# A change to a kernel

A Trainium2 kernel in raw Bass. Each change is traced through the code before it is run; then its result is given, and at the end why.

## The inputs

From the reference program:

~~~python
kernel_name = 'mk_gps_d4_gnn_r32_3acf6d'
~~~

The reference program's inputs, by name, type and shape:

~~~text
x: float32 [3125, 256]
src: int32 [50000]
dst: int32 [50000]
edge_weight: float32 [50000]
node_vec: float32 [3125]
L0_gnn_weight: float32 [256, 256]
L0_gnn_bias: float32 [256]
L0_mix_Wq: float32 [256, 256]
L0_mix_bq: float32 [256]
L0_mix_Wk: float32 [256, 256]
L0_mix_bk: float32 [256]
L0_mix_Wv: float32 [256, 256]
L0_mix_bv: float32 [256]
L0_mix_Wo: float32 [256, 256]
L0_mix_bo: float32 [256]
L0_mix_W1: float32 [256, 1024]
L0_mix_b1: float32 [1024]
L0_mix_W2: float32 [1024, 256]
L0_mix_b2: float32 [256]
L0_mix_ln1_g: float32 [256]
L0_mix_ln1_b: float32 [256]
L0_mix_ln2_g: float32 [256]
L0_mix_ln2_b: float32 [256]
L0_ffn_Wr: float32 [256, 8]
L0_ffn_br: float32 [8]
L0_ffn_W1: float32 [8, 256, 256]
L0_ffn_b1: float32 [8, 256]
L0_ffn_g1: float32 [8, 256]
L0_ffn_be1: float32 [8, 256]
L0_ffn_m1: float32 [8, 256]
L0_ffn_v1: float32 [8, 256]
L0_ffn_W2: float32 [8, 256, 256]
L0_ffn_b2: float32 [8, 256]
L0_ffn_g2: float32 [8, 256]
L0_ffn_be2: float32 [8, 256]
L0_ffn_m2: float32 [8, 256]
L0_ffn_v2: float32 [8, 256]
L0_ffn_Wo: float32 [8, 256, 256]
L0_ffn_bo: float32 [8, 256]
L1_gnn_W1: float32 [512, 256]
L1_gnn_a_src1: float32 [1, 4, 128]
L1_gnn_a_dst1: float32 [1, 4, 128]
L1_gnn_b1: float32 [512]
L1_gnn_W2: float32 [256, 512]
L1_gnn_a_src2: float32 [1, 1, 256]
L1_gnn_a_dst2: float32 [1, 1, 256]
L1_gnn_b2: float32 [256]
L1_mix_kln_weight: float32 [8, 1, 32]
L1_mix_kln_bias: float32 [8, 1, 32]
L1_mix_vln_weight: float32 [8, 1, 32]
L1_mix_vln_bias: float32 [8, 1, 32]
L1_ffn_Wr: float32 [256, 8]
L1_ffn_W1s: float32 [256, 1024]
L1_ffn_b1s: float32 [1024]
L1_ffn_W2s: float32 [1024, 256]
L1_ffn_b2s: float32 [256]
L1_ffn_W1p: float32 [8, 256, 1024]
L1_ffn_b1p: float32 [8, 1024]
L1_ffn_W2p: float32 [8, 1024, 256]
L1_ffn_b2p: float32 [8, 256]
L2_gnn_W1: float32 [256, 256]
L2_gnn_a_src1: float32 [4, 64]
L2_gnn_a_dst1: float32 [4, 64]
L2_gnn_b1: float32 [256]
L2_gnn_W2: float32 [256, 256]
L2_gnn_a_src2: float32 [1, 256]
L2_gnn_a_dst2: float32 [1, 256]
L2_gnn_b2: float32 [256]
L2_mix_t: float32 [4]
L2_mix_w_qkv: float32 [256, 384]
L2_mix_mem_kv: float32 [2, 4, 32, 4]
L2_mix_w_out: float32 [128, 256]
L2_mix_b_out: float32 [256]
L2_mix_g_out: float32 [256]
L2_mix_g_pre: float32 [256]
L2_ffn_attention_mask: float32 [8, 1, 1, 128]
L2_ffn_wr: float32 [256, 1]
L2_ffn_br: float32 [1]
L2_ffn_w1: float32 [256, 1024]
L2_ffn_b1: float32 [1024]
L2_ffn_w2: float32 [1024, 256]
L2_ffn_b2: float32 [256]
L3_gnn_gat_w: float32 [256, 256]
L3_gnn_gat_a_src: float32 [4, 64]
L3_gnn_gat_a_tgt: float32 [4, 64]
L3_gnn_gat_b: float32 [256]
L3_gnn_ln_local_g: float32 [256]
L3_gnn_ln_local_b: float32 [256]
L3_gnn_ln_global_g: float32 [256]
L3_gnn_ln_global_b: float32 [256]
L3_gnn_ln2_g: float32 [256]
L3_gnn_ln2_b: float32 [256]
L3_gnn_in_proj_w: float32 [512, 256]
L3_gnn_conv_w: float32 [256, 4]
L3_gnn_conv_b: float32 [256]
L3_gnn_x_proj_w: float32 [48, 256]
L3_gnn_dt_proj_w: float32 [256, 16]
L3_gnn_dt_proj_b: float32 [256]
L3_gnn_A_log: float32 [256, 16]
L3_gnn_D_param: float32 [256]
L3_gnn_out_proj_w: float32 [256, 256]
L3_gnn_wl: float32 [256, 256]
L3_gnn_wg: float32 [256, 256]
L3_gnn_ff1_w: float32 [512, 256]
L3_gnn_ff1_b: float32 [512]
L3_gnn_ff2_w: float32 [256, 512]
L3_gnn_ff2_b: float32 [256]
L3_mix_Wq: float32 [256, 256]
L3_mix_Wk: float32 [256, 256]
L3_mix_Wv: float32 [256, 256]
L3_mix_Wm: float32 [256, 256]
L3_mix_W1: float32 [512, 512]
L3_mix_W2: float32 [512, 256]
L3_mix_g1: float32 [256]
L3_mix_b1: float32 [256]
L3_mix_g2: float32 [256]
L3_mix_b2: float32 [256]
L3_ffn_gate_w: float32 [256, 8]
L3_ffn_gate_b: float32 [8]
L3_ffn_w1: float32 [8, 256, 1024]
L3_ffn_b1: float32 [8, 1024]
L3_ffn_w2: float32 [8, 1024, 256]
L3_ffn_b2: float32 [8, 256]
~~~

## The kernel

This version passes the check below. Parts that the changes do not touch are left out, as marked.

~~~python
from contextlib import ExitStack
import concourse.bass as bass
from concourse import mybir
from concourse.alu_op_type import AluOpType as ALU
F32 = mybir.dt.float32
BF16 = mybir.dt.bfloat16
I32 = mybir.dt.int32
ACT = mybir.ActivationFunctionType
AX = mybir.AxisListType
ts = bass.ts
N = 3125
E = 50000
D = 256
KD = D // 128
P = 125
T = N // P
U = 5
CW = 448
NCH = 7
NC = NCH * CW
FE = -(-E // 128)
F = -(-FE // 4) * 4
# ... lines 23 to 28 stand in the diff
TT = ET // CT
NEG = -1e30
BLOCKS = 8
VECTORS = ["L0_mix_ln1_g", "L0_mix_ln1_b", "L0_mix_ln2_g", "L0_mix_ln2_b", "L0_mix_bq", "L0_mix_bo", "L2_mix_g_pre",
           "L2_mix_g_out", "L2_mix_b_out", "L3_gnn_ln_global_g", "L3_gnn_ln_global_b", "L3_gnn_ln_local_g",
           "L3_gnn_ln_local_b", "L3_gnn_ln2_g", "L3_gnn_ln2_b", "L3_gnn_dt_proj_b", "L3_gnn_conv_b", "L3_gnn_D_param",
           "L3_mix_g1", "L3_mix_b1", "L3_mix_g2", "L3_mix_b2"]
SMALL = {"L0_mix_b1": 8, "L0_mix_b2": 2, "L1_ffn_b1s": 8, "L1_ffn_b2s": 2, "L2_ffn_b1": 8, "L2_ffn_b2": 2, "L3_gnn_ff1_b": 4,
         "L3_gnn_ff2_b": 2}
BN = ["b1", "g1", "be1", "m1", "v1", "b2", "g2", "be2", "m2", "v2", "bo"]
SMALL.update({"L0_ffn_" + x: 16 for x in BN})
class Stage:
    count = 0
    def __init__(self, nc):
        self.nc = nc
        self.mem = ExitStack()
        self.sems = []
        Stage.count += 1
        self.n = Stage.count
    def sb(self, name, shape, dt=F32):
        return self.mem.enter_context(self.nc.sbuf_tensor(f"{name}_{self.n}", shape, dt))
    def sem(self, name):
        s = self.nc.alloc_semaphore(f"{name}_{self.n}")
        self.sems.append(s)
        return s
    def __enter__(self):
        return self
    def __exit__(self, *exc):
        if exc[0] is None and self.sems:
            self.nc.clear_and_free_semaphores(self.sems)
            self.nc.all_engine_barrier()
        self.mem.close()
class Chain:
    def __init__(self, eng, sem, base=0):
        self.eng, self.sem, self.base, self.n = eng, sem, base, 0
    def __call__(self, ins):
        self.n += 1
        ins.then_inc(self.sem, 1)
        self.eng.wait_ge(self.sem, self.base + self.n)
def blocks(v, n=128):
    return v.rearrange("(m p) -> p m", p=n)
def over(ap, n):
    return bass.AP(ap.tensor, ap.offset, [[0, n]] + [list(d) for d in ap.ap])
def norm_cols(nc, G, src, dst, gain=None, shift=None, add=None, unbounded=False):
    C = dst if add is None else src
    with Stage(nc) as s:
        xs, sqs = [[s.sb(f"{x}{j}", [128, CW]) for j in range(2)] for x in ("xs", "sqs")]
        sq = [s.sb(f"sq{j}", [128, KD, CW]) for j in range(2)]
        root = s.sb("root", [128, NC])
        halves, mean_done, cen_done, sq_done, sq_sums, var_done, ln_done, root_done, steps = [
            s.sem(x) for x in ("halves", "mean", "cen", "sq", "sq_sums", "var", "ln", "root", "steps")]
# ... lines 80 to 159 left out
def rms_cols(nc, G, src, dst, gain, add=None):
    with Stage(nc) as s:
# ... lines 162 to 167 left out
        with nc.Block() as block:
# ... lines 169 to 197 left out
            def _(v):
                c = Chain(v, steps)
                for i in range(NCH):
# ... lines 201 to 204 left out
                    to = dst if add is None else tmp
# ... lines 206 to 214 left out
def dense_cols(nc, G, src, kc, w, mo, out, bias=None, func=ACT.Identity, add=None, kp=128, mp=128):
    NB = min(mo, 4)
    with Stage(nc) as s:
        W = s.sb("W", [kp, kc, mo * mp])
        B = bias if bias is not None else s.sb("B", [mp, mo])
        loaded, mm_done, out_done, zeroed = [s.sem(x) for x in ("loaded", "mm", "out", "zeroed")]
        with nc.Block() as block:
# ... lines 222 to 225 left out
            def _(pe):
                pe.wait_ge(loaded, 16)
                for i in range(NCH):
                    for m in range(mo):
                        pe.wait_ge(out_done, i * mo + m + 1)
                        for k in range(kc):
                            mm = pe.matmul(G.PS[0:mp, m % NB, 0:CW], W[:, k, ts(m, mp)], src[:, k, ts(i, CW)],
                                           start=(k == 0), stop=(k == kc - 1))
                        mm.then_inc(mm_done, 1)
            def evacuate(eng, one):
                eng.sem_inc(out_done, NB)
# ... lines 237 to 243 left out
            if add is not None:
                @block.vector
                def _(v):
                    evacuate(v, lambda i, m: v.scalar_tensor_tensor(
                        out=out[:, m, ts(i, CW)], in0=G.PS[0:mp, m % NB, 0:CW], scalar=B[:, m:m + 1],
                        in1=add[:, m, ts(i, CW)], op0=ALU.add, op1=ALU.add))
            else:
                @block.scalar
                def _(act):
                    evacuate(act, lambda i, m: act.activation(
                        out[:, m, ts(i, CW)], G.PS[0:mp, m % NB, 0:CW], func, bias=B[:, m:m + 1]))
def project_rows(nc, G, src, kc, parts, M, dst, bias=(), kp=128, mul=None, store=None):
    with Stage(nc) as s:
        W = s.sb("W", [kp, kc, M])
        B = s.sb("B", [P, M]) if bias else None
        loaded, mm_done, out_done, stored = [s.sem(x) for x in ("loaded", "mm", "out", "stored")]
        n_loads = 16 * (len(parts) + len(bias))
        with nc.Block() as block:
# ... lines 262 to 285 left out
            def _(v):
                v.sem_inc(out_done, U)
                v.wait_ge(loaded, n_loads)
                for i in range(T // U):
                    for u in range(U):
                        t = i * U + u
                        v.wait_ge(mm_done, U + t + 1)
                        to = dst[:, ts(t, 1), :].rearrange("p a m -> p (a m)")
                        if bias:
                            ins = v.tensor_tensor(to, G.PS[0:P, u, 0:M], B[:, :], ALU.add)
                        elif mul is not None:
                            ins = v.tensor_scalar(to, G.PS[0:P, u, 0:M], mul[:, ts(t, 1)], None, ALU.mult)
                        else:
                            ins = v.tensor_copy(to, G.PS[0:P, u, 0:M])
                        ins.then_inc(out_done, 1)
def rows_to_cols(nc, G, rows, M, dst, add=False):
    mo = M // 128
    with Stage(nc) as s:
        turned, out_done = [s.sem(x) for x in ("turned", "out")]
        with nc.Block() as block:
            @block.tensor
            def _(pe):
                pe.sem_inc(turned, U)
                for i in range(T // U):
                    for u in range(U):
                        pe.wait_ge(out_done, i * U + u + 1)
                        for m in range(mo):
                            mm = pe.transpose(G.PS[:, u, m * P:(m + 1) * P], rows[:, i * U + u, ts(m, 128)], G.ident[0:P, 0:P])
# ... lines 314 to 329 left out
def elu_to_cols(nc, G, rows, M, dst):
    mo = M // 128
    with Stage(nc) as s:
# ... lines 333 to 335 left out
        with nc.Block() as block:
            @block.tensor
            def _(pe):
                for t in range(T):
# ... lines 340 to 342 left out
                    for m in range(mo):
                        mm = pe.transpose(PS[:, t % 6, m * P:(m + 1) * P], rows[:, t, ts(m, 128)], G.ident[0:P, 0:P])
# ... lines 345 to 413 left out
def ffn(nc, G, src, kc, w1, b1, w2, b2, F, func, out, base=None, chunks=range(NCH), weights=None, load=True, beside=Idle(), late=False):
    MH = F // 128
    with Stage(nc) as s:
# ... lines 417 to 419 left out
        Y = s.sb("Y", [128, KD, CW])
        up_done, h_done, down_done, y_done, out_done = [s.sem(x) for x in ("up", "h", "down", "y", "out")]
        with nc.Block() as block:
# ... lines 423 to 475 left out
            def _(v):
# ... lines 477 to 479 left out
                for i, c in enumerate(chunks):
                    if not late:
                        v.wait_ge(down_done, 4 + (i + 1) * MH)
                        for o in range(KD):
                            to = Y[:, o, :] if base is not False else out[:, o, ts(c, CW)]
                            ins = v.tensor_scalar(to, G.PS[:, 4 + o, 0:CW], b2[:, o:o + 1], None, ALU.add)
# ... lines 486 to 530 left out
def finish(nc, G, src, out):
    with Stage(nc) as s:
        rows = s.sb("rows", [P, T, D])
        by_row = src[:, :, 0:N].rearrange("p m (q t) -> p m q t", t=T)
        stored, turned, out_done = [s.sem(x) for x in ("stored", "turned", "out")]
        def store(eng, j):
            for i in range(j, T // U, 2):
                eng.wait_ge(out_done, (i + 1) * U)
                eng.dma_start(out.rearrange("(p t) d -> p t d", t=T)[:, i * U:(i + 1) * U, :],
                              rows[:, i * U:(i + 1) * U, :]).then_inc(stored, 16)
        with nc.Block() as block:
            @block.sync
            def _(sp):
                store(sp, 0)
                sp.wait_ge(stored, 16 * (T // U))
            @block.scalar
            def _(act):
                store(act, 1)
                act.wait_ge(stored, 16 * (T // U))
            @block.tensor
            def _(pe):
                for t in range(T):
                    if t >= 6:
                        pe.wait_ge(out_done, t - 5)
                    for m in range(KD):
                        mm = pe.transpose(G.PS[0:P, t % 6, ts(m, 128)], by_row[:, m, :, t], G.ident[:, :])
                    mm.then_inc(turned, 1)
            @block.vector
            def _(v):
                for t in range(T):
                    v.wait_ge(turned, t + 1)
                    v.tensor_copy(rows[:, t, :], G.PS[0:P, t % 6, 0:D]).then_inc(out_done, 1)
def cols_to_rows(nc, G, src, rows, kb=KD):
    with Stage(nc) as s:
        turned, out_done = [s.sem(x) for x in ("turned", "out")]
        with nc.Block() as block:
# ... lines 567 to 576 left out
            def _(v):
                v.sem_inc(out_done, U)
                for i in range(T // U):
                    for u in range(U):
                        t = i * U + u
                        v.wait_ge(turned, U + t + 1)
                        v.tensor_copy(rows[:, ts(t, 1), :].rearrange("p a m -> p (a m)"),
# ... lines 584 to 692 left out
class Spread(Idle):
    def __init__(self, G, s, put, top, far):
        self.G, self.put, self.top, self.far = G, put, top, far
        self.rows = s.sb("token_rows", [P, T, D])
# ... lines 697 to 705 left out
    def vector_first(self, v):
        for t in range(T):
            v.wait_ge(self.turned, t + 1)
            v.tensor_copy(self.rows[:, t, :], self.G.PS[0:P, 6 + t % 2, 0:D]).then_inc(self.copied, 1)
    def gpsimd(self, pool):
        for t in range(T):
            pool.wait_ge(self.copied, t + 1)
            for a in range(self.top):
                pool.indirect_dma_start(self.far[:, :], bass.IndirectOffsetOnAxis(ap=self.put[:, t, a:a + 1], axis=0),
                                        self.rows[:, t, :], None).then_inc(self.moved, 16)
# ... lines 716 to 752 left out
def experts_ffn(nc, G, w1, b1, w2, b2, F, func, n, S, NT, tile_expert):
    MH, RB = F // 128, S // 128
    with Stage(nc) as s:
# ... lines 756 to 758 left out
        H, Y = s.sb("H", [128, MH, S]), [s.sb(f"Y{j}", [128, RB, D]) for j in range(2)]
# ... lines 760 to 764 left out
        rows = lambda of, t: of[ts(t, S), :].rearrange("(a p) d -> p a d", p=128)
        expert = lambda eng, t: t if tile_expert is None else eng.value_load(tile_expert[0:1, ts(t, 1)], min_val=0, max_val=n - 1)
        with nc.Block() as block:
            @block.sync
            def _(sp):
                sp.sem_inc(freed, 2)
                for i in range(NT // 2):
                    for j in range(2):
# ... lines 773 to 775 left out
                        sp.dma_start(X[j][:, :, :], rows(G.slots, t)).then_inc(loaded[j], 16)
# ... lines 777 to 846 left out
            def _(pool):
                for i in range(NT // 2):
                    for j in range(2):
                        t = i * 2 + j
                        pool.wait_ge(y_done, 2 + (t + 1) * RB)
                        pool.dma_start(rows(G.results, t), Y[j][:, :, :]).then_inc(stored[j], 16)
# ... lines 853 to 867 left out
def routed_ffn(nc, G, I, wr, br, experts, n, top, func, S, shared=None):
# ... lines 869 to 893 left out
def bn_ffn(nc, G, I, out, n_exp=8):
    names = ["W1", "W2", "Wo"]
    w = [I["L0_ffn_" + x] for x in names]
    with Stage(nc) as s:
# ... lines 898 to 904 left out
        Y = s.sb("Y", [128, KD, CW])
# ... lines 906 to 981 left out
                    c(v.tensor_tensor(SH[:, l, :], SH[:, l, :], a("be"), ALU.add))
# ... lines 983 to 1004 left out
class Ranking(Idle):
# ... lines 1006 to 1037 left out
    def vector_first(self, v):
# ... lines 1039 to 1041 left out
        self.finish(v)
# ... lines 1043 to 1046 left out
    def finish(self, v):
        c, part = self.c, self.part
        c(v.tensor_tensor(part[:, 0:2, :], part[:, 0:2, :], part[:, 2:4, :], ALU.add))
        c(v.tensor_tensor(self.dst[:, :], part[:, 0, :], part[:, 1, :], ALU.add))
# ... lines 1051 to 1080 left out
def top_k_ffn(nc, G, I):
    kept = N // 2 - 1
    with Stage(nc) as s:
# ... lines 1084 to 1089 left out
        Y = s.sb("Y", [128, KD, NC])
# ... lines 1091 to 1120 left out
def outer_sums(nc, G, Kr, Vr, dst, ksum=None, kb=KD, extra=None, scale=1.0):
    with Stage(nc) as s:
        Z = s.sb("Z", [P, 128])
        S = s.sb("S", [128, kb])
# ... lines 1125 to 1209 left out
def key_value_sums(nc, G, wk, wv, bk, bv, kv, ksum):
    V0, RS = D, 4
    with Stage(nc) as s:
        W = s.sb("W", [128, KD, 2 * D])
        B = s.sb("B", [P, 2 * D]) if bk is not None else None
        R = [s.sb(f"R{j}", [P, D + 2 * 129]) for j in range(RS)]
        low = [s.sb(f"low{j}", [P, D]) for j in range(RS)]
        S = s.sb("S", [128, KD])
# ... lines 1218 to 1222 left out
        with nc.Block() as block:
# ... lines 1224 to 1259 left out
            def _(v):
# ... lines 1261 to 1275 left out
                def finish(t):
                    r = R[t % RS]
                    v.wait_ge(exp_done, t + 1)
                    v.wait_ge(moved, t + 1)
                    v.scalar_tensor_tensor(out=r[:, 0:D], in0=r[:, 0:D], scalar=0.0, in1=low[t % RS][:, :],
                                           op0=ALU.max, op1=ALU.add).then_inc(key_done, 1)
# ... lines 1282 to 1284 left out
                for t in range(T):
                    evacuate(t)
                    if t >= 1:
                        finish(t - 1)
                finish(T - 1)
# ... lines 1290 to 1352 left out
        attend_cols(nc, G, G.xn, kv, None, o, add=G.xn)
        add_cols(nc, flat3(G.xT), flat3(o))
def mix2(nc, G, I):
    p = lambda n: I["L2_mix_" + n]
    HID = 128
    with Stage(nc) as s:
# ... lines 1359 to 1362 left out
        with Stage(nc) as s2:
            R = s2.sb("R", [P, T, 3 * HID])
            sums = s2.sb("sums", [128, 1, 128])
# ... lines 1366 to 1417 left out
            outer_sums(nc, G, R[:, :, HID:2 * HID], R[:, :, 2 * HID:3 * HID], ctxm, sums, kb=1,
                       extra=(mem[:, 0, :], mem[:, 1, :]))
            def divide(c, v):
                c(v.tensor_reduce(part[:, :], sums[:, 0, :], AX.X, ALU.max))
# ... lines 1422 to 1440 left out
        copy_cols(nc, cat[:, 0:2, :], G.xn[:, :, :])
        ffn(nc, G, cat, 4, p("W1"), G.zero, p("W2"), G.zero, 512, ACT.Relu, q, base=False)
        norm_cols(nc, G, q, G.xT, gain=G.vec("L3_mix_g2"), shift=G.vec("L3_mix_b2"), add=G.xT)
        add_cols(nc, flat3(G.xT), flat3(G.xn))
class ScoreWeights:
    def __init__(self, G, I, s):
        p = lambda n: I[n]
        flat3a, flat2a = lambda n: p(n).rearrange("a h c -> (a h c)"), lambda n: p(n).rearrange("h c -> (h c)")
        self.G = G
        self.layers = [(p("L1_gnn_W1"), 2, 512, 4, flat3a("L1_gnn_a_src1"), flat3a("L1_gnn_a_dst1")),
                       (p("L1_gnn_W2"), 4, D, 1, flat3a("L1_gnn_a_src2"), flat3a("L1_gnn_a_dst2")),
                       (p("L2_gnn_W1_T"), 2, D, 4, flat2a("L2_gnn_a_src1"), flat2a("L2_gnn_a_dst1")),
                       (p("L2_gnn_W2_T"), 2, D, 1, flat2a("L2_gnn_a_src2"), flat2a("L2_gnn_a_dst2")),
                       (p("L3_gnn_gat_w"), 2, D, 4, flat2a("L3_gnn_gat_a_src"), flat2a("L3_gnn_gat_a_tgt"))]
        self.A = [s.sb(f"A{i}", [128, W // 128, 2 * H]) for i, (_, _, W, H, _, _) in enumerate(self.layers)]
        self.Wt = [s.sb(f"Wt{i}", [128, W // 128, kc * 128]) for i, (_, kc, W, _, _, _) in enumerate(self.layers)]
        self.O = [s.sb(f"O{i}", [128, kc, 2 * H]) for i, (_, kc, _, H, _, _) in enumerate(self.layers)]
        self.zeroed, self.mm_done, self.copied, self.stored = [s.sem("score_" + x) for x in ("zeroed", "mm", "copied", "stored")]
        self.loaded = [s.sem(f"score_loaded{i}") for i in range(len(self.layers))]
    def gpsimd(self, pool):
        for a in self.A:
            pool.memset(a[:, :, :], 0.0).then_inc(self.zeroed, 1)
    def load(self, act):
        for i, (wt, _, W, H, a_src, a_dst) in enumerate(self.layers):
            act.dma_start(self.Wt[i][:, :, :], wt.rearrange("(c p) k -> p c k", p=128)).then_inc(self.loaded[i], 16)
            act.wait_ge(self.zeroed, i + 1)
            m = min(W // H, 128)
            for j, a in enumerate((a_src, a_dst)):
                for r in range(0, W, m):
                    h, p0 = r // (W // H), r % 128
                    act.dma_start(self.A[i][p0:p0 + m, r // 128, j * H + h:j * H + h + 1],
                                  a[r:r + m].rearrange("(p a) -> p a", a=1)).then_inc(self.loaded[i], 16)
    def tensor(self, pe):
        for i, (_, kc, W, H, _, _) in enumerate(self.layers):
            pe.wait_ge(self.loaded[i], 16 * (1 + 2 * (W // min(W // H, 128))))
            for k in range(kc):
                for c in range(W // 128):
                    mm = pe.matmul(self.G.PS[:, 3, i * 32 + k * 2 * H:i * 32 + (k + 1) * 2 * H], self.Wt[i][:, c, ts(k, 128)], self.A[i][:, c, :],
                                   start=(c == 0), stop=(c == W // 128 - 1))
            mm.then_inc(self.mm_done, 1)
    def vector(self, v):
        for i, (_, kc, _, H, _, _) in enumerate(self.layers):
            v.wait_ge(self.mm_done, len(self.layers))
            v.tensor_copy(self.O[i][:, :, :], self.G.PS[:, 3, i * 32:i * 32 + kc * 2 * H].rearrange("p (k h) -> p k h", k=kc)).then_inc(self.copied, 1)
    def sync(self, sp):
        for i, (_, kc, _, H, _, _) in enumerate(self.layers):
            sp.wait_ge(self.copied, i + 1)
            sp.dma_start(self.G.wa[i].rearrange("(k p) h -> p k h", p=128), self.O[i][:, :, :]).then_inc(self.stored, 16)
        sp.wait_ge(self.stored, 16 * len(self.layers))
class Scatter(Idle):
    def __init__(self, G, s, later):
        self.G, self.now = G, FE - later
# ... lines 1493 to 1498 stand in the diff
        for f in range(self.now, FE):
            self.send(pool, f)
    def sync(self, sp):
        sp.wait_ge(self.scattered, 16 * FE)
        sp.dma_start(self.G.edges[:, :, :], self.G.sorted[0:ET * 128, :].rearrange("(p j) w -> p j w", p=128)).then_inc(self.fetched, 16)
        sp.wait_ge(self.fetched, 16)
def sort_edges(nc, G, I, scatter):
    MAGIC = 12582912.0
    NBATCH, NQ, GB = F // FB, F // 4, FB // 4
    with Stage(nc) as s:
        raw, val = s.sb("raw", [128, 2, 4, 128], I32), s.sb("val", [128, 2, 4, 128])
        col, hi, lo = [s.sb(x, [128, 2, F]) for x in ("col", "hi", "lo")]
        rows, fill = scatter.rows, s.sb("fill", [128, ET, 4], I32)
        oh = [s.sb(f"oh{j}", [128, FB, P], BF16) for j in range(2)]
        oh_hi, src_hi = s.sb("oh_hi", [128, F, T], BF16), [s.sb(f"src_hi{j}", [128, FB, T], BF16) for j in range(2)]
        dst_lo, src_lo = [s.sb(x, [128, 2, 4, P], BF16) for x in ("dst_lo", "src_lo")]
        ohT = [s.sb(f"ohT{j}", [P, 4, 128]) for j in range(2)]
        cnt = s.sb("cnt", [P, 3, 5, T])
        tot, ends, base_b = [s.sb(x, [128, T]) for x in ("tot", "ends", "base_b")]
        tot_i = s.sb("tot_i", [128, T], I32)
        batch_i, batch_no, bucket_f = s.sb("batch_i", [1, NG], I32), s.sb("batch_no", [1, NG]), s.sb("bucket_f", [1, NG])
        ranks, base, place = [s.sb(x, [128, F]) for x in ("ranks", "base", "place")]
        place_i, tile_i = scatter.place, s.sb("tile_i", [128, FB], I32)
        low_f, tile_f = s.sb("low_f", [128, FB]), s.sb("tile_f", [128, FB])
        near, lo_b = [s.sb(f"near{j}", [128, 512]) for j in range(4)], s.sb("lo_b", [128, 2, F], BF16)
        near_got, row_stored = [s.sem(f"near{j}") for j in range(4)], s.sem("row_stored")
        junk, junk2 = s.sb("junk", [128, 4, 128]), s.sb("junk2", [128, 4, T])
        late = s.sb("late", [128, 2])
        spare_i, spare, bad, none = s.sb("spare_i", [P, T], I32), s.sb("spare", [P, T]), s.sb("bad", [P, T]), s.sb("none", [P, T])
        start0 = s.sb("start0", [P, T])
        low_i = s.sb("low_i", [P, T], I32)
        made, loaded, filled, turned, steps, hot, tallied, deg, summed = [s.sem(x) for x in (
            "made", "loaded", "filled", "turned", "steps", "hot", "tallied", "deg", "summed")]
        hotT_mm, hotT_out, cnt_made, ranked, looked, based, dst_hot, src_hot, counted, src_done, placed = [s.sem(x) for x in (
            "hotT_mm", "hotT_out", "cnt_made", "ranked", "looked", "based", "dst_hot", "src_hot", "counted", "src_done",
            "placed")]
        src_hi_made, place_steps = s.sem("src_hi_made"), s.sem("place_steps")
        chosen = s.sem("chosen")
        vectors, cleared, nothing_made = [s.sem(x) for x in ("vectors", "cleared", "nothing")]
        nothing = s.sb("nothing", [128, 4 * D])
        scores = ScoreWeights(G, I, s)
        PS = G.PS
        with nc.Block() as block:
            @block.sync
            def _(sp):
                sp.wait_ge(made, 1)
                for j, name in enumerate(("src", "dst")):
                    whole = 128 * 128 * 3
                    sp.dma_start(raw[:, j, 0:3, :], I[name][0:whole].rearrange("(g r p) -> r g p", r=128, p=128)).then_inc(loaded, 16)
                    sp.dma_start(raw[0:6, j, 3, :], I[name][whole:whole + 768].rearrange("(r p) -> r p", p=128)).then_inc(loaded, 16)
                    sp.dma_start(raw[6:7, j, 3, 0:E - whole - 768],
                                 I[name][whole + 768:E].rearrange("(r p) -> r p", r=1)).then_inc(loaded, 16)
                sp.wait_ge(steps, 1)
                whole = 128 * 128 * 3
                sp.dma_start(G.dst_row[0:whole].rearrange("(g r p) -> r g p", r=128, p=128), val[:, 1, 0:3, :]).then_inc(row_stored, 16)
                sp.dma_start(G.dst_row[whole:F * 128].rearrange("(r p) -> r p", p=128), val[0:F - 384, 1, 3, :]).then_inc(row_stored, 16)
                sp.dma_start(G.noise[:, :], I["node_vec"].rearrange("(t p) -> p t", p=P)).then_inc(vectors, 16)
# ... lines 1556 to 1657 left out
            def _(v):
# ... lines 1659 to 1671 left out
                for k in range(NBATCH):
# ... lines 1673 to 1676 left out
                    if k == 0:
                        c(v.memset(rows[:, :, :], 0))
                        c(v.tensor_copy(rows[:, :, 0], col[:, 0, :]))
                        c(v.tensor_copy(rows[:, :, 1:2].bitcast(F32).rearrange("p f a -> p (f a)"), col[:, 1, :]))
                        c(v.tensor_copy(rows[:, :, 2:3].bitcast(F32).rearrange("p f a -> p (f a)"), lo[:, 1, :]))
# ... lines 1682 to 1776 left out
def edge_views(nc, G):
    MAGIC = 12582912.0
    with Stage(nc) as s:
# ... lines 1780 to 1790 left out
        with nc.Block() as block:
            @block.vector
            def _(v):
# ... lines 1794 to 1820 left out
                for to, at in ((G.in_first, 0), (G.in_last, 127)):
                    c(v.tensor_tensor(eq[:, :, :], dstT[:, :, :], dstT[:, :, at:at + 1].to_broadcast([TT, CT, 128]), ALU.is_equal))
                    c(v.tensor_scalar(to[:, :, :], eq[:, :, :], -1.0, -NEG, ALU.add, ALU.mult))
# ... lines 1824 to 1875 left out
def edge_weights(nc, G, AL, H, TW, loops, everywhere, sums, spare=None):
# ... lines 1877 to 1879 left out
    with Stage(nc) as s:
# ... lines 1881 to 1888 left out
        Z, B = [s.sb(x, [TT, CT, H, 128]) for x in ("Z", "B")]
# ... lines 1890 to 1896 left out
        split, hot, gathered, taken, summed, steps, dmoved, dgot, dload, zturned, tail, ready, rows_done, exp_done, back, out = [
            s.sem(x) for x in ("split", "hot", "gathered", "taken", "summed", "steps", "dmoved", "dgot", "dload", "zturned", "tail",
                               "ready", "rows", "exp", "back", "out")]
# ... lines 1900 to 1905 left out
        with nc.Block() as block:
            @block.gpsimd
            def _(pool):
# ... lines 1909 to 1918 left out
                if sums:
                    for g in range(sums.slots):
                        sums.gather(pool, g)
            @block.sync
            def _(sp):
                def rows(k):
# ... lines 1925 to 1934 left out
                rows(0)
                rows(1)
                for k in range(NQ // 2):
                    if k + 2 < NQ // 2:
                        rows(k + 2)
# ... lines 1940 to 2072 left out
                    v.wait_ge(rows_done, 1)
                    c(v.tensor_reduce(top[:, :], PS[0:1, 0, 0:TT], AX.X, ALU.max))
                    v.sem_inc(ready, 1)
                    v.wait_ge(rows_done, 2)
                    c(v.tensor_copy(wide[:, :], PS[0:TT, 1, 0:1]))
                    v.tensor_scalar(flat(Z), flat(Z), wide[:, :], None, ALU.subtract).then_inc(tail, 1)
                    return
                v.sem_inc(ready, 1)
                c(v.memset(rowI[:, :, :], NEG))
                v.wait_ge(rows_done, 1)
                c(v.tensor_tensor_scan(rowF[:, 0, :], G.gates[0:H, 0, :], PS[0:H, 0, 0:ET], NEG, ALU.add, ALU.max))
                c(v.tensor_tensor_scan(rowF[:, 1, ::-1], G.gates[0:H, 1, ::-1], PS[0:H, 1, 0:ET][:, ::-1], NEG, ALU.add, ALU.max))
                c(v.tensor_tensor(rowI[:, 0, 1:ET], rowF[:, 0, 0:ET - 1], G.cont[0:H, 1:ET], ALU.add))
                c(v.tensor_tensor(rowI[:, 1, 0:ET - 1], rowF[:, 1, 1:ET], G.cont[0:H, 1:ET], ALU.add))
                v.sem_inc(ready, 1)
                v.wait_ge(rows_done, 2)
                c(v.tensor_copy(sc[:, :, :, :], PS[0:TT, 2, 0:2 * CT * H].rearrange("p (a c h) -> p a c h", a=2, c=CT)))
                for j, mask in enumerate((G.in_first, G.in_last)):
                    for g in range(CT):
                        for h in range(H):
                            ins = v.scalar_tensor_tensor(out=B[:, g, h, :], in0=mask[:, g, :], scalar=sc[:, j, g, h:h + 1],
                                                         in1=B[:, g, h, :], op0=ALU.add, op1=ALU.max)
                    c(ins)
                if loops:
                    c(v.tensor_tensor(flat(Z), flat(Z), flat(B), ALU.subtract))
                    for g in range(CT):
                        ins = v.tensor_tensor(B[:, g, :, :], B[:, g, :, :], G.ends_run[:, g, :].unsqueeze(1).to_broadcast([TT, H, 128]),
                                              ALU.mult)
                    ins.then_inc(tail, 1)
                else:
                    v.tensor_tensor(flat(Z), flat(Z), flat(B), ALU.subtract).then_inc(tail, 1)
class EdgeSums:
    def __init__(self, G, s, table, W, H, TW, acc, slots, room=None, bank=0, banks=None, split=None, clock=True):
        self.G, self.table, self.W, self.H, self.TW, self.acc, self.slots = G, table, W, H, TW, acc, slots
        self.HT = TW.shape[2] if H else 0
        self.WH = W + self.HT
        self.wide = self.WH > 512
        self.bank, self.clock = bank, clock and not self.wide
        self.banks = banks or (3 if self.wide else 5)
        self.C = W // H if H else W
        self.split = split or (0 if H <= 1 else H // 2)
        if room is None:
            self.R = s.sb("R", [128, slots, self.WH])
        else:
            self.R = room[:, 0:slots * self.WH].rearrange("p (u w) -> p u w", u=slots)
        self.hot = [s.sb(f"hot{j}", [128, TB, P]) for j in range(HB)]
        self.got = [s.sem(f"got{j}") for j in range(slots)]
        self.summed, self.put, self.hot_done, self.tails, self.low, self.high = [s.sem("edge_" + x) for x in (
            "summed", "put", "hot", "tails", "low", "high")]
    def gather(self, pool, g):
# ... lines 2123 to 2128 stand in the diff
        eng.wait_ge(self.got[g % self.slots], 16 * (g // self.slots + 1))
    def scalar(self, act, g):
        if not self.H:
            return
        u, C = g % self.slots, self.C
        self.landed(act, g)
        for h in range(self.split, self.H):
            ins = act.activation(self.R[:, u, h * C:(h + 1) * C], self.R[:, u, h * C:(h + 1) * C], ACT.Copy, scale=self.TW[:, g, h:h + 1])
        ins.then_inc(self.high, 1)
    def one_hots(self, v, b):
        if b >= HB:
            v.wait_ge(self.summed, (b - HB + 1) * TB)
        v.tensor_tensor(self.hot[b % HB][:, :, :], self.G.iota[:, :].unsqueeze(1).to_broadcast([128, TB, P]),
                        self.G.edges[:, b * TB:(b + 1) * TB, 2:3].bitcast(F32).to_broadcast([128, TB, P]),
                        ALU.is_equal).then_inc(self.hot_done, 1)
    def scale(self, v, b):
        if not self.H:
            return
        g, n = b * TB, self.split
        u = g % self.slots
        if g >= self.slots:
            v.wait_ge(self.summed, g + TB - self.slots)
        v.tensor_copy(self.R[:, u:u + TB, self.W:self.WH], self.TW[:, g:g + TB, :]).then_inc(self.tails, 1)
        if n:
            for j in range(TB):
                self.landed(v, g + j)
            r = self.R[:, u:u + TB, 0:n * self.C].rearrange("p t (h c) -> p t h c", h=n)
            v.tensor_tensor(r, r, self.TW[:, g:g + TB, 0:n].unsqueeze(3).to_broadcast([128, TB, n, self.C]), ALU.mult).then_inc(self.low, 1)
    def targets(self, nc, b):
        _, blocks_of = nc.values_load_multi_w_load_instructions(
            self.G.bucket[0:1, ts(b, TB)], engines=[mybir.EngineType.DVE], min_val=0, max_val=T - 1,
            skip_runtime_bounds_check_because="a count of at most T - 1 comparisons that hold")
        return blocks_of
    def add(self, v, g, b):
        k = g % self.banks
        v.wait_ge(self.summed, g + 1)
        if g:
            v.wait_ge(self.put, g)
        to = self.acc[:, ts(b, 1), 0:self.WH].rearrange("p a w -> p (a w)")
        if self.wide:
            to = to.rearrange("p (a w) -> p a w", a=2)
            v.tensor_tensor(to, to, self.G.PS[0:P, 2 * k:2 * k + 2, 0:self.WH // 2], ALU.add).then_inc(self.put, 1)
        else:
            v.tensor_tensor(to, to, self.G.PS[0:P, self.bank + k, 0:self.WH], ALU.add).then_inc(self.put, 1)
    def tensor(self, pe, g):
        u, k, half, b = g % self.slots, g % self.banks, self.WH // 2, g // TB
        hot = self.hot[b % HB][:, g % TB, :]
        pe.wait_ge(self.hot_done, b + 1)
        if self.H:
            pe.wait_ge(self.tails, b + 1)
# ... lines 2179 to 2181 left out
        if not self.H:
            self.landed(pe, g)
# ... lines 2184 to 2195 left out
def aggregate(nc, G, sums, early=0, own=None, ranking=None):
    NB = ET // TB
    with Stage(nc) as s:
        own_here = s.sem("own")
        with nc.Block() as block:
            @block.sync
            def _(sp):
                if ranking:
                    ranking.sync(sp)
                if own is not None:
                    sp.dma_start(own[:, :, :], sums.table.rearrange("(t p) d -> p t d", p=P)).then_inc(own_here, 16)
                    sp.wait_ge(own_here, 16)
            @block.gpsimd
            def _(pool):
                for g in range(early, ET):
                    sums.gather(pool, g)
            @block.scalar
            def _(act):
                for g in range(ET):
                    sums.scalar(act, g)
            @block.vector
            def _(v):
                if ranking:
                    ranking.start(v)
                sums.one_hots(v, 0)
                sums.one_hots(v, 1)
                to = sums.targets(nc, 0)
                sums.scale(v, 0)
                for b in range(NB):
                    if b + 2 < NB:
                        sums.one_hots(v, b + 2)
                    if b + 1 < NB:
                        to_next = sums.targets(nc, b + 1)
                        sums.scale(v, b + 1)
                    for j in range(TB):
                        sums.add(v, b * TB + j, to[j])
                    to = to_next
                    if ranking and b >= 8 and b % 3 == 0 and (b - 8) // 3 < T:
                        ranking.step(v, (b - 8) // 3)
                if ranking:
                    ranking.finish(v)
            @block.tensor
            def _(pe):
                if ranking:
                    ranking.tensor(pe)
                for _ in range(0 if sums.wide else 16):
                    keep_clock(pe, G)
                for g in range(ET):
                    sums.tensor(pe, g)
def table_rows(nc, G, src, kc, w, W, table, wa=None, H=0, AL=None, mul=None, acc=None, park=()):
    pair = W + 2 * H > 512
    NB = 4 if pair else 6
    with Stage(nc) as s:
        Wt = s.sb("Wt", [128, kc, W + 2 * H])
        B = [s.sb(f"B{j}", [P, U, W]) for j in range(2)]
# ... lines 2251 to 2259 left out
        with nc.Block() as block:
            @block.sync
            def _(sp):
# ... lines 2263 to 2265 left out
                for to, of in park:
                    sp.dma_start(to, of).then_inc(parked, 16)
# ... lines 2268 to 2278 left out
            def _(pe):
                pe.wait_ge(loaded, n_loads)
                for t in range(T):
                    b = t % NB
                    if t >= NB:
                        pe.wait_ge(out_done, t - NB + 1)
                        if H:
                            pe.wait_ge(scores, t - NB + 1)
# ... lines 2287 to 2295 left out
            def _(v):
                for t in range(T):
                    b, i = t % NB, t // U
                    to = B[i % 2][:, t % U, :]
# ... lines 2300 to 2306 left out
                    if mul is not None:
                        v.tensor_scalar(to, ps, mul[:, t:t + 1], None, ALU.mult).then_inc(out_done, 1)
                    else:
                        v.tensor_copy(to, ps).then_inc(out_done, 1)
def gat(nc, G, layer, src, kc, w, W, H, bias, acc, slots, loops=False, eps=0.0, everywhere=False, room=None, spare=None):
    C, HT = W // H, H * (1 + loops)
    table = G.table[0:N * W].rearrange("(n w) -> n w", w=W)
    with Stage(nc) as s:
        AL, TW = s.sb("AL", [P, T, 2 * H]), s.sb("TW", [128, ET, HT])
# ... lines 2316 to 2318 left out
        sums = early or EdgeSums(G, s, table, W, H, TW, acc, slots)
# ... lines 2320 to 2322 left out
        aggregate(nc, G, sums, slots if early else 0, own)
# ... lines 2324 to 2373 left out
def gnn0(nc, G, I):
    table = G.table[0:N * D].rearrange("(n w) -> n w", w=D)
    with Stage(nc) as s:
# ... lines 2377 to 2381 left out
        ranking, sums = Ranking(G, s, key, place), EdgeSums(G, s, table, D, 0, None, acc, 24)
# ... lines 2383 to 2395 left out
        aggregate(nc, G, sums, ranking=ranking)
# ... lines 2397 to 2408 left out
        rows_to_cols(nc, G, acc, D, G.xT, add=True)
def far_to_cols(nc, G, far, M, dst):
    mo = M // 128
    with Stage(nc) as s:
# ... lines 2413 to 2415 left out
        to = dst[:, :, 0:N].rearrange("p m (q t) -> p m q t", t=T)
# ... lines 2417 to 2420 left out
        with nc.Block() as block:
# ... lines 2422 to 2438 left out
            def _(v):
                v.memset(dst[:, :, N:NC], 0.0)
                for t in range(T):
                    v.wait_ge(turned, t + 1)
                    v.tensor_copy(to[:, :, :, t],
# ... lines 2444 to 2466 left out
def gather_to_cols(nc, G, far, index, dst):
    with Stage(nc) as s:
        rows = s.sb("rows", [P, T, D])
        got = [s.sem(f"got{i}") for i in range(T // U)]
        turned, out_done = s.sem("turned"), s.sem("out")
        with nc.Block() as block:
            @block.gpsimd
            def _(pool):
                for t in range(T):
                    pool.indirect_dma_start(rows[:, t, :], None, far[:, :],
                                            bass.IndirectOffsetOnAxis(ap=index[:, t:t + 1], axis=0)).then_inc(got[t // U], 16)
            @block.tensor
            def _(pe):
                for t in range(T):
# ... lines 2481 to 2484 left out
                    for m in range(KD):
                        mm = pe.transpose(G.PS[:, t % 6, m * P:(m + 1) * P], rows[:, t, ts(m, 128)], G.ident[0:P, 0:P])
# ... lines 2487 to 2493 left out
def dma(nc, to, of):
    with Stage(nc) as s:
        done = s.sem("done")
        with nc.Block() as block:
            @block.sync
            def _(sp):
                sp.dma_start(to, of).then_inc(done, 16)
# ... lines 2501 to 2613 left out
def state_scan(nc, G, xc, dt, X, z, A_log, Dp, S, y, acc, make_sums):
    UN = S * KD
    with Stage(nc) as s:
# ... lines 2617 to 2625 left out
        sums, acc_clear, NB = make_sums(s), s.sem("acc_clear"), ET // TB
        with nc.Block() as block:
            @block.gpsimd
            def _(pool):
                pool.memset(acc[:, :, :], 0.0).then_inc(acc_clear, 1)
                for g in range(ET):
                    sums.gather(pool, g)
# ... lines 2633 to 2636 left out
            def _(act):
# ... lines 2638 to 2643 left out
                for m in range(NCH * S):
# ... lines 2645 to 2652 left out
                    for g in range(m * TB, m * TB + TB) if m < NB else []:
                        sums.scalar(act, g)
# ... lines 2655 to 2658 left out
            def _(pe):
# ... lines 2660 to 2667 left out
                for m in range(NCH * S):
# ... lines 2669 to 2676 left out
                    for g in range((m - 1) * TB, m * TB) if 1 <= m <= NB else []:
                        sums.tensor(pe, g)
                add_up(NCH * S - 2)
                add_up(NCH * S - 1)
            @block.vector
            def _(v):
                v.wait_ge(a_done, 1)
                v.tensor_scalar(A[:, :, :], A[:, :, :], -1.0, None, ALU.mult).then_inc(a_done, 1)
                v.memset(last[:, :, :], 0.0).then_inc(cleared, 1)
                v.wait_ge(cleared, 1)
                def drive(m):
                    i, t = divmod(m, S)
                    if t == 0:
                        if i:
                            v.wait_ge(dB_done, m)
                        v.tensor_tensor(u[:, :, :], dt[:, :, ts(i, CW)], xc[:, :, ts(i, CW)], ALU.mult).then_inc(u_done, 1)
                        v.wait_ge(u_done, i + 1)
                    v.wait_ge(spread, m + 1)
                    if m >= 2:
                        v.wait_ge(h_done, (m - 1) * KD)
                    v.tensor_tensor(dB[m % 2][:, :, :], u[:, :, :], PS[:, 2 * (m % 2):2 * (m % 2) + 1, 0:CW].to_broadcast([128, KD, CW]),
                                    ALU.mult).then_inc(dB_done, 1)
                def read_out(m):
                    v.wait_ge(h_done, (m + 1) * KD)
                    if m >= 2:
                        v.wait_ge(summed, m - 1)
                    v.tensor_tensor(hc[m % 2][:, :, :], h[m % 2][:, :, :],
                                    PS[:, 2 * (m % 2) + 1:2 * (m % 2) + 2, 0:CW].to_broadcast([128, KD, CW]), ALU.mult).then_inc(hc_done, 1)
                def finish(i):
                    v.wait_ge(summed, (i + 1) * S)
                    for k in range(KD):
                        v.scalar_tensor_tensor(out=y[:, k, ts(i, CW)], in0=xc[:, k, ts(i, CW)], scalar=Dp[:, k:k + 1],
                                               in1=PS[:, 4 + k, 0:CW], op0=ALU.mult, op1=ALU.add).then_inc(y_steps, 1)
                    v.wait_ge(y_steps, (i + 1) * KD)
                    v.tensor_tensor(y[:, :, ts(i, CW)], y[:, :, ts(i, CW)], z[:, :, ts(i, CW)], ALU.mult).then_inc(out_done, 1)
                drive(0)
                v.wait_ge(acc_clear, 1)
                sums.one_hots(v, 0)
                sums.one_hots(v, 1)
                to = sums.targets(nc, 0)
                sums.scale(v, 0)
                for m in range(NCH * S):
                    i, t = divmod(m, S)
                    v.wait_ge(dB_done, m + 1)
                    if m >= 2:
                        v.wait_ge(hc_done, m - 1)
                        v.wait_ge(last_done, m - 1)
                    if i:
                        v.wait_ge(last_done, m - S + 1)
                    for k in range(KD):
# ... lines 2727 to 2739 stand in the diff
                    if m + 1 < NB:
# ... lines 2741 to 2747 stand in the diff
def settle(nc, G, acc, W, H, bias, eps):
    C = W // H
    with Stage(nc) as s:
        M, Bw = s.sb("M", [P, T, H]), s.sb("Bw", [P, W])
        steps, loaded = s.sem("steps"), s.sem("loaded")
        with nc.Block() as block:
            @block.sync
            def _(sp):
                sp.dma_start(Bw[:, :], over(bias, P)).then_inc(loaded, 16)
            @block.vector
            def _(v):
                c = Chain(v, steps)
                c(v.tensor_scalar(M[:, :, :], acc[:, :, W:W + H], eps, None, ALU.add))
                c(v.reciprocal(M[:, :, :], M[:, :, :]))
                for h in range(H):
                    r = acc[:, :, h * C:(h + 1) * C]
                    c(v.tensor_tensor(r, r, M[:, :, h:h + 1].to_broadcast([P, T, C]), ALU.mult))
                v.wait_ge(loaded, 16)
                c(v.tensor_tensor(acc[:, :, 0:W], acc[:, :, 0:W], Bw[:, :].unsqueeze(1).to_broadcast([P, T, W]), ALU.add))
def gnn3(nc, G, I):
    p = lambda n: I["L3_gnn_" + n]
    S, R = 16, 16
    far = G.far[0:N * D].rearrange("(n w) -> n w", w=D)
    table = G.table[0:N * D].rearrange("(n w) -> n w", w=D)
    both = G.xx[:, :, :].rearrange("p a b -> p (a b)")
    H, W = 4, D
    acc = both[0:P, 0:T * (W + H)].rearrange("p (t w) -> p t w", t=T)
    room = both[:, T * (W + H):]
    with Stage(nc) as s:
        place_i = G.place
        restored = s.sem("restored")
        AL, TW = s.sb("AL", [P, T, 2 * H]), s.sb("TW", [128, ET, H])
        table_rows(nc, G, G.xn, KD, p("gat_w_T"), W, table, G.wa[4], H, AL, park=((G.kept[0], flat3(G.xT)), (G.kept[1], flat3(G.xn))))
        edge_weights(nc, G, AL, H, TW, False, True, None)
        def beside(stage):
            return EdgeSums(G, stage, table, W, H, TW, acc, 20, room, bank=6, banks=2, split=1, clock=False)
        with Stage(nc) as s2:
            xc, z = s2.sb("xc", [128, KD, NC]), s2.sb("z", [128, KD, NC])
            with Stage(nc) as s3:
                xp = s3.sb("xp", [128, KD, NC])
                spread_tokens(nc, G, place_i[:, :].unsqueeze(2), 1, far)
                far_to_cols(nc, G, far, D, xp)
                raw = s3.sb("raw", [128, KD, NC])
                w = p("in_proj_w_T")
                dense_cols(nc, G, xp, KD, w[:, 0:D], KD, raw)
                dense_cols(nc, G, xp, KD, w[:, D:2 * D], KD, z)
                act_cols(nc, z[:, :, :], ACT.Silu)
                conv(nc, G, raw, p("conv_w"), G.vec("L3_gnn_conv_b"), xc)
            dt = s2.sb("dt", [128, KD, NC])
            w = p("x_proj_w_T")
# ... lines 2798 to 2811 left out
            finish(nc, G, z, far)
# ... lines 2813 to 2843 left out
def build(nc, I, out):
    class G:
        pass
    with ExitStack() as mem:
        mem.enter_context(nc.allow_non_contiguous_dma(reason="biases, a feature to a partition"))
# ... lines 2849 to 2852 left out
        G.blockmask, G.before, G.upto = sb("blockmask", [128, 128]), sb("before", [P, P]), sb("upto", [P, P])
        G.after = sb("after", [128, 128])
# ... lines 2855 to 2916 left out
        finish(nc, G, G.xT, out)
# ... lines 2918 to 2934 left out
~~~

## The check

Each version is built for the chip and then run in the instruction-level simulator with its race detector on. The run must end, and the outputs must be finite and agree with the reference within bounds. A version can fail by a data race, a semaphore race, a deadlock, NaN or inf, wrong values, a read of memory that it has not written, or a refusal by the build. The simulator fills memory that was never written with NaN and refuses most reads of bytes that still belong to an earlier tile.

## Change 1, to the kernel above

~~~diff
--- before.py
+++ after.py
@@ -23,6 +23,7 @@
 FB = 28
 EB = 1
 HB, TB = 3, 4
+IN_FLIGHT = 4
 NG = -(-((E + T * (EB * 128 - 1)) // (EB * 128)) // 8) * 8
 ET = NG * EB
 CT = 4
@@ -1493,6 +1494,8 @@
         self.rows, self.place = s.sb("edge_rows", [128, F, 4], I32), s.sb("edge_place", [128, F], I32)
         self.scattered, self.fetched = s.sem("scattered"), s.sem("fetched")
     def send(self, pool, f):
+        if f > IN_FLIGHT:
+            pool.wait_ge(self.scattered, 16 * (f - IN_FLIGHT))
         pool.indirect_dma_start(self.G.sorted[:, :], bass.IndirectOffsetOnAxis(ap=self.place[:, f:f + 1], axis=0),
                                 self.rows[:, f, :], None).then_inc(self.scattered, 16)
     def gpsimd(self, pool):
@@ -2123,6 +2126,8 @@
         u = g % self.slots
         if g >= self.slots:
             pool.wait_ge(self.summed, g - self.slots + 1)
+        if g >= IN_FLIGHT:
+            self.landed(pool, g - IN_FLIGHT)
         pool.indirect_dma_start(self.R[:, u, 0:self.W], None, self.table[:, :],
                                 bass.IndirectOffsetOnAxis(ap=self.G.edges[:, g, 0:1], axis=0)).then_inc(self.got[u], 16)
     def landed(self, eng, g):
@@ -2727,13 +2732,17 @@
                         v.wait_ge(dA_done, m * KD + k + 1)
                         v.tensor_tensor_scan(h[m % 2][:, k, :], dA[(m * KD + k) % 4][:, :], dB[m % 2][:, k, :], last[:, k, t:t + 1],
                                              ALU.mult, ALU.add).then_inc(h_done, 1)
-                    if t == 1 and i:
-                        finish(i - 1)
+                        if k == 0:
+                            if t == 1 and i:
+                                finish(i - 1)
+                            if m < NB:
+                                sums.add(v, m * TB, to[0])
                     if m < NB:
-                        sums.add(v, m * TB, to[0])
                         sums.add(v, m * TB + 1, to[1])
                     if m + 1 < NCH * S:
                         drive(m + 1)
+                    if m < NB:
+                        sums.add(v, m * TB + 2, to[2])
                     read_out(m)
                     if m + 2 < NB:
                         sums.one_hots(v, m + 2)
@@ -2741,7 +2750,6 @@
                         to_next = sums.targets(nc, m + 1)
                         sums.scale(v, m + 1)
                     if m < NB:
-                        sums.add(v, m * TB + 2, to[2])
                         sums.add(v, m * TB + 3, to[3])
                     to = to_next
                 finish(NCH - 1)
~~~

### Trace

1. The diff, in order.
 - Hunk 1: adds the constant `IN_FLIGHT = 4`.
 - Hunk 2, `Scatter.send`: Pool waits on `scattered` at `16 * (f - IN_FLIGHT)` when `f > 4`, before the indirect DMA from `rows[:, f, :]` into `G.sorted`.
 - Hunk 3, `EdgeSums.gather`: for `g >= 4`, Pool waits `landed(pool, g - 4)`, that is `got[(g-4) % slots]`, before the gather into `R[:, u]`.
 - Hunk 4, `state_scan`, vector: `finish(i - 1)` and `sums.add(v, m*TB, to[0])` move between scan k=0 and scan k=1. The add of `m*TB + 2` moves from after `sums.scale` to between `drive(m + 1)` and `read_out(m)`. PSUM banks 4, 5 (`finish`), 6, 7 (adds) and 0 to 3 (`drive`, `read_out`). Semaphores `h_done`, edge `summed`, `put`, `y_steps`.
 - Hunk 5: removes the old place of add +2.

2. Constants. FE = ceil(50000/128) = 391. NG: (50000 + 25*127)/128 = 53175/128, rounded up to 416, a multiple of 8, so ET = 416 and NB = 104. NCH*S = 7*16 = 112. No buffer grows. `IN_FLIGHT` is a module name, defined before any class method runs.

3. Hunk 3, semaphore values. With slots = 20 in `state_scan`: g = 4 waits `got[0] >= 16`; g = 23 waits summed >= 4, then `got[19] >= 16`; g = 24 waits `got[0] >= 32`, the second gather of slot 0, issued at g = 20; g = 415 waits on gather 411, slot 11, value 16*21. Could another gather's increments on the same semaphore meet the wait? The next gather of slot (g-4) % 20 is g+16, which Pool has not issued. The previous one, g-24, is one whole round below the value, and the wait needs all 16 of the newer one. The value is reached exactly when gather g-4 is complete. Closed by `.then_inc(self.got[u], 16)`, one semaphore per slot.

4. Hunk 3, deadlock. Gather g-4 is always issued before g on the same Pool stream, and a DMA in flight does not wait on a semaphore. In `gat`, where `early` is set, the first `slots` gathers are issued in `edge_weights` and the rest by `range(early, ET)`; the first of the rest waits on gathers already issued, and `got` lives on in `sums`. The wait adds no cycle. `self.landed` is an existing method taking `eng` and `g`. Closed.

5. Hunk 4, `finish` between the scans. At m = 17 (i = 1, t = 1) it runs after scan k=0. It waits state `summed >= 16`, needing `add_up(15)` and so `hc_done` from `read_out(15)`, issued by Vector two trips before. The last two `add_up` calls stand after PE's loop, so `add_up(m - 2)` in trip m fits: trip 17 does `add_up(15)`. The next group into banks 4 and 5, `add_up(16)`, falls in PE trip 18, ahead of block 17's tensor work. Vector's add of g = 68 needs that tensor work, and `finish(0)` stands before the add in the new code too. No cycle appears here.

6. Hunk 4, add +0 between the scans. At m = 0: scan k=0 gives `h_done` 1, then the add waits edge `summed >= 1`. PE does block 0 in its trip 1 and needs `tails`, `low` and `high`. `sums.scale(v, 0)` is issued before the loop, and `high` comes from ACT's trip 0. Scan k=1 now stands behind this. Question: does ACT in trip m, or PE in trip m+1, wait for `h_done` of (m+1)*KD before the edge work? That would be a cycle, since scan k=1 gives that count. Vector waits only for `last_done >= m - 1`, so the save of `last` for m can come later than ACT's scalars of trip m. Lines 2645 to 2652 and 2655 to 2658 are left out, so the place of that save cannot be read. What PE needs from Vector, `hc_done` of m-1, was given in the trip before. Not decided by the printed lines, and no finding is made.

7. Add +2 before `read_out(m)`. PE's tensor for g = 4m+2 needs bank 6 + g%2 free, that is the put of 4m, already issued by Vector. At m = 50: g = 202, bank 6, wait `summed >= 203`, and `put >= 202` from adds through 201. Order is 200, 201, 202, 203, as before. PE's block m was already required complete through 4m+1 before `read_out(m)`, and the four tensors of a block follow one another in one PE loop. ACT's scalars of 4m..4m+3 stand together too. At m = 103: g = 414, and `to` was set at m = 102. After m = 103 no add runs. Closed by `for g in range((m - 1) * TB, m * TB)`.

8. Data in hunk 4. The adds touch `acc` in `G.xx` and banks 6 and 7; the scans touch `h`, `dA`, `dB` and `last`; `finish` touches `y` and banks 4 and 5. None meets another. `acc` read-modify-writes stay ordered by `v.wait_ge(self.put, g)`. `finish` writes `y` of the earlier chunk only. Closed.

9. Hunk 2, first trips. Pool issues f = 0..4 with no wait: five DMAs, each adding 16 to the one semaphore `scattered`. At f = 5 it waits `scattered >= 16`. The increments that can make up the 16 are those of DMAs 0, 1, 2, 3 and 4. Does anything make them come from DMA 0? Each send is an indirect DMA from Pool. The Trainium skill's DMA page says a DMA's 16 is the count of up to 16 engines that finish independently, and that with two DMAs in flight on one semaphore a wait meant for the earlier can pass on the later one's early completions. It asks for one semaphore per in-flight slot. Four increments from each of four different DMAs would also meet this wait.

10. Hunk 2, middle and last. At f = 200: DMAs 0..199 are issued, 3200 increments in all, and the wait is for 3136. The missing 64 may belong to any of the DMAs still running, not only to 196..199. At f = 390: the wait is 6176 of 6240 issued. Every wait from f = 5 to f = 390 is a partial count. Before the change, the printed wait on this semaphore was `sp.wait_ge(self.scattered, 16 * FE)`, all 391 at once, which is sound whatever the completion order.

11. Does the ambiguity do harm to data? `rows` and `place` hold every f separately and nothing is reused on the strength of the wait, so values stay right and no memory race follows. The later fetch still waits the full 6256. Deadlock is out too: the issued count always exceeds the wait by 64. What remains is the wait itself, which different increments can meet, and that is a fault class the race detector reports.

12. Contrast inside the kernel: `gather_to_cols` gives each group of U gathers its own `got[t // U]`, `experts_ffn` uses `stored[j]` and `loaded[j]`, and `EdgeSums` uses one `got` per slot. `finish` shares `stored` between two queues but waits only for the total. The new scatter wait is the printed exception on a shared DMA semaphore.

13. Weighing. Step 9 stands on every schedule, since five DMAs share the semaphore at the first new wait, and sorting comes before `state_scan`. The possible cycle of step 6 hangs on unseen lines and would be met much later. The gather throttle and the moved adds hold. The forecast is a semaphore race at the wait on `scattered`; the doubt is whether the detector treats one Pool queue's DMAs as finishing in order.

Verdict before the run: it fails with a semaphore race (chance of passing: 30 in 100).

### Result

The version failed with a semaphore race.

~~~text
SemaphoreRace: Pool (I-619) waits for semaphore $100 scattered_3 >= 16, which can be met by Pool (I-604) (incremented it to 16) and also by Pool (I-616) (incremented it to 80): on hardware the wait may pass after either.
~~~

## Trying a fix

Step 9 found this: Pool's wait I-619, `scattered_3` >= 16, is the send at f = 5. I-604 reaches 16 and I-616 reaches 80, so five sends share one count. Each send in flight needs its own semaphore; the final wait must cover them all.

~~~diff
--- before.py
+++ after.py
@@ -1493,15 +1493,17 @@
         self.G, self.now = G, FE - later
         self.rows, self.place = s.sb("edge_rows", [128, F, 4], I32), s.sb("edge_place", [128, F], I32)
-        self.scattered, self.fetched = s.sem("scattered"), s.sem("fetched")
+        self.scattered = [s.sem(f"scattered{j}") for j in range(IN_FLIGHT + 1)]
+        self.fetched = s.sem("fetched")
     def send(self, pool, f):
         if f > IN_FLIGHT:
-            pool.wait_ge(self.scattered, 16 * (f - IN_FLIGHT))
+            pool.wait_ge(self.scattered[f % (IN_FLIGHT + 1)], 16 * (f // (IN_FLIGHT + 1)))
         pool.indirect_dma_start(self.G.sorted[:, :], bass.IndirectOffsetOnAxis(ap=self.place[:, f:f + 1], axis=0),
-                                self.rows[:, f, :], None).then_inc(self.scattered, 16)
+                                self.rows[:, f, :], None).then_inc(self.scattered[f % (IN_FLIGHT + 1)], 16)
     def gpsimd(self, pool):
         for f in range(self.now, FE):
             self.send(pool, f)
     def sync(self, sp):
-        sp.wait_ge(self.scattered, 16 * FE)
+        for j in range(IN_FLIGHT + 1):
+            sp.wait_ge(self.scattered[j], 16 * len(range(j, FE, IN_FLIGHT + 1)))
         sp.dma_start(self.G.edges[:, :, :], self.G.sorted[0:ET * 128, :].rearrange("(p j) w -> p j w", p=128)).then_inc(self.fetched, 16)
         sp.wait_ge(self.fetched, 16)
~~~

Send f now waits for all increments of send f - 5 on its own semaphore; the next user of that semaphore is f itself, issued after the wait. The final counts are 79 and four times 78 sends, 391 in all. Four more semaphores are held. A left-out use of `scattered` would break the build, and the cycle left open by step 6 may still show. Both seem less likely than a pass. Chance of passing: 68 in 100.

The patched version passed the check.

The run confirms that the patched version passes the check, though it was not run on a chip. The patch cures the fault: a wait for send f - 5 now equals everything issued on its semaphore, and up to five sends still overlap. None of the overlap that the throttle was meant to allow is given up; the cost is four more semaphores. The pass also shows that the cycle feared from step 6 does not occur in the simulator. The gather throttle and the moved adds were not tested alone.

## Why change 1 failed

The rule that decides the case is that a wait must not be one that different increments can meet. It comes from the Trainium skill's DMA page: up to 16 engines finish independently, so two DMAs in flight on one semaphore can fill each other's count. Before the change, the printed wait asked for the whole total, which no partial set of increments can meet.

On a chip the values would likely stay right (not run). `self.rows[:, f, :]` and `self.place[:, f:f + 1]` are separate per send, and the fetch still waits for the full `16 * FE`. Only the throttle would be looser than meant.

The trace in hindsight. The forecast before the change's run was right, and step 9 decided it. Recounted, the figures of step 10 hold: 3136 of 3200 at send 200 and 6176 of 6240 at send 390, with 6256 in total. The placing of `add_up(16)` in step 5 rested on left-out lines, and step 6 left a possible cycle open for the same reason. The patched version keeps the moved adds and the gather throttle, so in the simulator neither deadlocks or races there. The closing doubt of step 13 is settled too, for this wait: the checker does not take the increments that these DMAs in flight from one Pool queue make on one semaphore as landing in order.

To carry over. When a throttle wait is added to a stream of DMAs that share one semaphore, check whether the value waited for equals everything issued on it so far. If later DMAs are already in flight and nothing orders their increments after the counted ones, wait for everything issued or give each in-flight slot its own semaphore.
